# A change to a kernel

A Trainium2 kernel in Tile. Each change is traced through the code before it is run; then its result is given, and at the end why.

## The inputs

The reference program's inputs, by name, type and shape:

~~~text
L0_attn_x: float32 [2, 1024, 256]
L0_attn_Wq: float32 [256, 256]
L0_attn_Wk: float32 [256, 256]
L0_attn_Wv: float32 [256, 256]
L0_attn_Wo: float32 [256, 256]
L0_ffn_w_gate_up: float32 [2048, 256]
L0_ffn_w_down: float32 [256, 1024]
L1_attn_Wq: float32 [2048, 256]
L1_attn_Wk: float32 [512, 256]
L1_attn_Wv: float32 [512, 256]
L1_attn_Wo: float32 [256, 2048]
L1_attn_Wkc: float32 [32, 128]
L1_attn_Wgslc: float32 [16, 256]
L1_attn_Wgswa: float32 [16, 256]
L1_ffn_w_gate: float32 [1024, 256]
L1_ffn_w_up: float32 [1024, 256]
L1_ffn_w_down: float32 [256, 1024]
L2_attn_W_in: float32 [256, 4640]
L2_attn_b_in: float32 [4640]
L2_attn_conv_w: float32 [2560, 4]
L2_attn_conv_b: float32 [2560]
L2_attn_A_log: float32 [32]
L2_attn_D_param: float32 [32]
L2_attn_dt_bias: float32 [32]
L2_attn_norm_w: float32 [2048]
L2_attn_W_out: float32 [2048, 256]
L2_attn_b_out: float32 [256]
L2_attn_mup_vector: float32 [4640]
L2_ffn_w1: float32 [704, 256]
L2_ffn_w2: float32 [704, 256]
L2_ffn_w3: float32 [256, 704]
L3_attn_Ws: float32 [256, 32]
L3_attn_Wa: float32 [256, 32]
L3_attn_Wo: float32 [256, 256]
L3_attn_bo: float32 [256]
L3_ffn_router_w: float32 [256, 16]
L3_ffn_W1: float32 [16, 256, 512]
L3_ffn_W2: float32 [16, 512, 256]
~~~

## The kernel

This version passes the check below. Parts that the changes do not touch are left out, as marked.

~~~python
import math
from contextlib import ExitStack
import concourse.bass as bass
import concourse.tile as tile
from concourse import mybir
from concourse._compat import with_exitstack
F32, I32, U32 = mybir.dt.float32, mybir.dt.int32, mybir.dt.uint32
AF = mybir.ActivationFunctionType
ALU = mybir.AluOpType
AX = mybir.AxisListType
PSUM = bass.MemoryType.PSUM
P = 128
B, T, D = 2, 1024, 256
NT = B * T // P
NB = B * T // 512
TPB = 4
QT = T // P
NSLOT = 47
# ... lines 19 to 25 stand in the diff
    V, S, G, PE = nc.vector, nc.scalar, nc.gpsimd, nc.tensor
    keep = ctx.enter_context(tc.tile_pool(name="keep", bufs=1))
    ring = ctx.enter_context(tc.tile_pool(name="ring", bufs=7))
    dram = ctx.enter_context(tc.tile_pool(name="dram", bufs=1, space=bass.MemoryType.DRAM))
    def load(dst, src):
        nc.sync.dma_start(out=dst, in_=src)
    def slot(name):
        return ring.tile([P, 2048], F32, tag="w", name=name)
    def part(t, at, k, m):
        return t[:, at : at + k * m].rearrange("p (k m) -> p k m", k=k)
    def rows(src):
        return src.rearrange("(k p) m -> p k m", p=P)
    def kept(name, shape):
        return keep.tile(shape, F32, tag=name, name=name)
    cst = kept("cst", [P, C_COLS])
    load(cst, a["cst"])
    ident = cst[:, C_ID : C_ID + P]
    negmask = cst[:, C_NEG : C_NEG + P]
    gt = cst[:, C_GT : C_GT + P]
    le = cst[:, C_LE : C_LE + P]
    ones = cst[:, C_ONE : C_ONE + P]
    sel = cst[:, C_SEL : C_SEL + 135]
    xs = []
    xsrc = a["x"].rearrange("b (i p) d -> (b i) p d", p=P)
    for i in range(NT):
# ... lines 51 to 58 stand in the diff
        xns, xnT = [], []
        for blk in range(NB):
            mv = pool.tile([P, TPB, 2], F32, tag="mv", name=f"mv{layer}_{blk}", bufs=2)
            for t in range(TPB):
                st = pool.tile([P, 6], F32, tag="st", name=f"st{layer}_{blk}_{t}", bufs=2)
                V.bn_stats(st, xs[blk * TPB + t])
                V.bn_aggr(mv[:, t, :], st)
            sd = pool.tile([P, TPB], F32, tag="sd", name=f"sd{layer}_{blk}", bufs=2)
            S.activation(sd, mv[:, :, 1], AF.Sqrt, bias=eps_t)
            rs = pool.tile([P, TPB], F32, tag="rs", name=f"rs{layer}_{blk}", bufs=2)
            V.reciprocal(rs, sd)
            for t in range(TPB):
                i = blk * TPB + t
                xn = pool.tile([P, D], F32, tag="xn", name=f"xn{layer}_{i}", bufs=xn_bufs)
                V.tensor_scalar(
                    xn, xs[i], mv[:, t, 0:1], rs[:, t : t + 1], op0=ALU.subtract, op1=ALU.mult
                )
                xns.append(xn)
            xt = keep.tile([P, 2, 512], F32, tag=f"xnT{blk}", name=f"xnT{layer}_{blk}")
            for k in range(2):
                pt = psum.tile([P, TPB, P], F32, tag="A", name=f"ln_ps{layer}_{blk}_{k}")
                for t in range(TPB):
                    PE.transpose(pt[:, t, :], xns[blk * TPB + t][:, k * P : (k + 1) * P], ident)
                S.copy(xt[:, k, :], pt.rearrange("p t q -> p (t q)"))
            xnT.append(xt)
        return xns, xnT
    def tok(xnT, i, k):
        return xnT[i // TPB][:, k, (i % TPB) * P : (i % TPB + 1) * P]
    def mm(out_, lhsT, rhs, first, last):
        PE.matmul(out_, lhsT=lhsT, rhs=rhs, start=first, stop=last)
    def add_to_x(i, ps):
        V.tensor_tensor(xs[i], ps, xs[i], ALU.add)
    def psum_pool(name):
        return tc.tile_pool(name=name, bufs=2, space=PSUM, reuse_waits="tile")
    def work_pool(name):
        return tc.tile_pool(name=name, bufs=2, reuse_waits="tile")
    turn = [0]
    def evacuate(dst, src):
        turn[0] += 1
        if turn[0] % 2:
            S.copy(dst, src)
        else:
            V.tensor_copy(dst, src)
    def softmax(pool, sc, n, pr, total, name):
        V.tensor_tensor(sc[:, n - P : n], sc[:, n - P : n], negmask, ALU.add)
        nmax = pool.tile([P, 1], F32, tag="nmax", name=f"nmax{name}", bufs=4)
        V.tensor_reduce(nmax, sc[:, :n], axis=AX.X, op=ALU.max, negate=True)
        S.activation(pr, sc[:, :n], AF.Exp, bias=nmax, accum_out=total)
    def ffn(pool, psum, xnT, layer, nh, gate_w, up_w, down_w, func):
        for blk in range(NB):
            hs = []
            for h, n in enumerate(nh):
                gp = psum.tile([P, 512], F32, tag="A", name=f"g{layer}_{blk}_{h}")
                up = psum.tile([P, 512], F32, tag="S", name=f"u{layer}_{blk}_{h}")
# ... lines 113 to 121 left out
            for t in range(TPB):
                op = psum.tile([P, D], F32, tag="O", name=f"d{layer}_{blk}_{t}")
                for h, n in enumerate(nh):
                    mm(op, hs[h][:n, t * P : (t + 1) * P], down_w(h), h == 0, h == len(nh) - 1)
                add_to_x(blk * TPB + t, op)
    def load_swiglu(gu_src, down_src, layer):
        gu = [slot(f"gu{layer}_{k}") for k in range(2)]
        for k in range(2):
            load(gu[k], gu_src[k * P : (k + 1) * P, :])
        dn = part(slot(f"dn{layer}"), 0, 8, D)
        load(dn, rows(down_src))
        return gu, dn
    w0a, w0b = slot("w0a"), slot("w0b")
    wq0, wk0, wv0 = (part(w0a, 512 * n, 2, D) for n in range(3))
    wo0 = part(w0b, 0, 4, D)
    load(wq0, rows(a["L0_wq"]))
    load(wk0, rows(a["L0_wk"]))
# ... lines 139 to 148 left out
        _, xnT = norm(pool, psum, 0, 5)
    with work_pool("l0") as pool, tc.tile_pool(
        name="l0_ps", bufs=1, space=PSUM, reuse_waits="tile"
    ) as psum:
        tabs = pool.tile([P, 2, T], F32, tag="tabs", name="tabs0", bufs=1)
        load(tabs, a["L0_rope"])
        load(wv0, rows(a["L0_wv"]))
        gu0, dn0 = load_swiglu(a["L0_gu"], a["L0_dn"], 0)
        load(wo0, rows(a["L0_wo"]))
        dnf = dn0.rearrange("p h d -> p (h d)")
        S.activation(dnf, dnf, AF.Copy, scale=0.5)
        turned = [
            [dram.tile([2 * P, T], F32, tag=f"{what}{b}", name=f"{what}{b}") for what in ("qd", "kd")]
            for b in range(B)
        ]
        nms = [pool.tile([P, 4, 4, 32], F32, tag=f"nm{n}", name=f"nm0_{n}", bufs=1) for n in range(2)]
        for nm in nms:
            G.memset(nm, 0.0)
        acc = psum.tile([P, 2, 256], F32, tag="O", name="acc0")
        def banks(of, n_, name):
            return [of.tile([P, 512], F32, tag=f"{name}{n}", name=f"{name}{n}") for n in range(n_)]
# ... lines 170 to 175 left out
        def bank():
            free.append(free.pop(0))
            return free[-1]
        def rotary(b, w_, c):
# ... lines 180 to 188 left out
            V.tensor_tensor(rot, ps, tabs[:, 0, cols].unsqueeze(1).to_broadcast([P, 2, 256]), ALU.mult)
# ... lines 190 to 193 left out
            G.tensor_tensor(rot, rot, t2, ALU.add)
            load(turned[b][w_].rearrange("(n p) t -> p n t", n=2)[:, :, cols], rot)
        qk, os_, vs = {}, {}, {}
        def fetch(b, g):
            both = []
            for w_ in range(2):
                t_ = pool.tile([P, T], F32, tag="qk", name=f"qk{b}_{g}_{w_}", bufs=8)
                G.memset(t_, float(w_))
                for j in range(4):
                    load(t_[32 * j + 1 : 32 * j + 17, :], turned[b][w_].rearrange("(r h) t -> h r t", h=16)[4 * g + j])
                both.append(t_)
            qk[b, g] = both
        def values(b, j):
# ... lines 207 to 210 left out
            for t in range(2):
                v = pool.tile([P, 16 * 17 + 15], F32, tag="v", name=f"v0_{b}_{2 * j + t}", bufs=10)
                G.memset(v, 1.0)
# ... lines 214 to 218 left out
        def maxima(mx, b, g, qt, c, w):
# ... lines 220 to 224 left out
            if c + w == n:
                V.tensor_tensor(
                    mx[:, :, w - P : w], mx[:, :, w - P : w],
                    negmask.unsqueeze(1).to_broadcast([P, 4, P]), ALU.add,
                )
            dst = nms[g % 2][:, qt % 4, :, 0:1]
            if c == 0:
                V.tensor_reduce(dst, mx[:, :, :w], axis=AX.X, op=ALU.max, negate=True)
            else:
                m2 = pool.tile([P, 4, 1], F32, tag="m2", name=f"m2{b}{g}{qt}{c}", bufs=4)
                V.tensor_reduce(m2, mx[:, :, :w], axis=AX.X, op=ALU.max, negate=True)
                V.tensor_tensor(dst, dst, m2, ALU.min)
        def take_off(mx, b, g, h):
# ... lines 238 to 241 left out
            V.tensor_tensor(q[:, cols], mx[:, 0, :], q[:, cols], ALU.add)
        def scores(sc, b, pair, jp, qc, kb):
# ... lines 244 to 253 left out
            if kb >= 2 * qc:
                pm = pT.rearrange("p j g q -> p (j g) q")[:, :, :P]
                G.affine_select(
# ... lines 257 to 276 left out
        def divide(b, pair, jp, h):
# ... lines 278 to 285 left out
            G.tensor_copy(rx, rc.unsqueeze(2).to_broadcast([P, 16, 32]))
            def back():
# ... lines 288 to 292 left out
            return back
        def project(b, pair, qt):
            i = b * QT + qt
            yp = bank()[:, :D]
# ... lines 297 to 300 left out
        def hidden(blk, h):
# ... lines 302 to 309 left out
            V.scalar_tensor_tensor(th, th, 1.0, ps[:, 0], op0=ALU.add, op1=ALU.mult)
# ... lines 311 to 313 left out
        def down(blk, t):
            op = bank()[:, :D]
# ... lines 316 to 322 left out
        begun, soon, later = [], [], []
# ... lines 324 to 330 left out
        def fill(us):
            owed[0] += us
            while owed[0] > 0 and (begun or soon or later):
                cost, work = (begun or soon or later).pop(0)
# ... lines 335 to 350 left out
        pairs = [(b, pair) for b in range(B) for pair in range(2)]
# ... lines 352 to 365 left out
        def round_(n, mx, sc):
# ... lines 367 to 387 left out
            if waiting[0]:
                b, pair, jp, qc, kb, _ = waiting[0]
                keep_sums(b, pair, jp, qc, kb)
                if kb == 2 * qc + 1 and qc % 2:
                    def division(b=b, pair=pair, jp=jp, h=qc // 2):
                        back = divide(b, pair, jp, h)
                        soon.insert(0, (0.45, back))
                    soon.append((1.2, division))
                    if jp == 1:
                        for qt in range(4 * (qc // 2), 4 * (qc // 2) + 4):
                            soon.append((0.85, lambda b=b, pair=pair, qt=qt: project(b, pair, qt)))
                if (b, pair, jp, qc) == (0, 1, 1, 3) and kb % 2:
                    soon.insert(0, (1.7, lambda j=kb // 2: values(1, j)))
            waiting[0] = now
        def phase(name):
            return tc.tile_pool(name=name, bufs=1, space=PSUM, reuse_waits="tile")
        with phase("l0_open") as some:
            free[1:] = banks(some, 6, "open")
            opening()
            free[:] = [m0]
        with phase("l0_max") as xp:
            mx = xp.tile([P, 4, 512], F32, tag="X", name="mx0")
            with phase("l0_lead") as some:
                free[1:] = banks(some, 2, "lead")
                for n in range(LEAD):
                    round_(n, mx, None)
                while begun:
                    fill(1.7)
                free[:] = [m0]
            with phase("l0_sc") as yp:
                sc = yp.tile([P, 2, 2, 256], F32, tag="Y", name="sc0")
                for n in range(LEAD, len(second_pass) + LEAD + 1):
                    round_(n, mx, sc)
        while begun or soon or later:
            fill(10.0)
    tc.no_sync_barrier()
    w1q = [slot(f"w1q{k}") for k in range(2)]
    w1kv = slot("w1kv")
    w1o = [part(slot(f"w1o{k}"), 0, 8, D) for k in range(2)]
    for k in range(2):
        load(w1q[k], a["L1_wq"][k * P : (k + 1) * P, :])
    w1k, w1v = part(w1kv, 0, 2, 512), part(w1kv, 1024, 2, 512)
    load(w1k, rows(a["L1_wk"]))
    load(w1v, rows(a["L1_wv"]))
    for k in range(2):
        load(w1o[k], rows(a["L1_wo"][k * 1024 : (k + 1) * 1024, :]))
    w1g = kept("w1g", [P, 2, 32])
    load(w1g, rows(a["L1_wg"]))
# ... lines 436 to 445 stand in the diff
        name="l1_ps", bufs=1, space=PSUM, reuse_waits="tile"
    ) as psum:
        tabs = pool.tile([P, 2, T], F32, tag="tabs", name="tabs1", bufs=1)
        load(tabs, a["L1_rope"])
        gu1, dn1 = load_swiglu(a["L1_gu"], a["L1_dn"], 1)
        def pe(out_, lhsT, rhs, first, last):
            tc.keep_in_program_order(PE.matmul(out_, lhsT=lhsT, rhs=rhs, start=first, stop=last))
        def pe_t(out_, in_):
            tc.keep_in_program_order(PE.transpose(out_, in_, ident))
        m1 = psum.tile([P, 512], F32, tag="M", name="m1")
        free = [m1]
        def bank():
            free.append(free.pop(0))
            return free[-1]
        gate = pool.tile([P, NT, 16], F32, tag="gate", name="gate1", bufs=1)
        def gates1():
            gp = bank().rearrange("p (i c) -> p i c", i=NT)
            for i in range(NT):
                for k in range(2):
                    pe(gp[:, i], tok(xnT, i, k), w1g[:, k, :], k == 0, k == 1)
            sg = pool.tile([P, NT, 32], F32, tag="t2", name="sg1")
            S.activation(sg, gp, AF.Sigmoid)
            V.tensor_tensor(gate, sg[:, :, :16], sg[:, :, 16:], ALU.add)
        def rope(dst, ps, cols, name):
            V.tensor_tensor(dst, ps, tabs[:, 0, cols], ALU.mult)
            t2 = pool.tile([P, 512], F32, tag="t2", name=f"t2{name}")
            V.tensor_tensor(t2[0:64], ps[64:128], tabs[64:128, 1, cols], ALU.mult)
            V.tensor_tensor(t2[64:128], ps[0:64], tabs[0:64, 1, cols], ALU.mult)
            G.tensor_tensor(dst, dst, t2, ALU.add)
        groups = [(b, g) for b in range(B) for g in range(4)]
        kTs, qTs, vgs = {}, {}, {}
        def key(b, g, h):
            if (b, g) not in kTs:
                kTs[b, g] = pool.tile([P, T], F32, tag="k1", name=f"kT1_{b}_{g}")
            cols = slice(h * 512, (h + 1) * 512)
            kp = bank()
            for k in range(2):
                pe(kp, w1k[:, k, g * P : (g + 1) * P], xnT[2 * b + h][:, k, :], k == 0, k == 1)
            rope(kTs[b, g][:, cols], kp, cols, f"k{b}_{g}_{h}")
        def query(b, g, j, h):
# ... lines 486 to 507 left out
        def phase(name):
            return tc.tile_pool(name=name, bufs=1, space=PSUM, reuse_waits="tile")
# ... lines 510 to 515 left out
        with phase("l1_main") as main:
            def scores(b, g, qt, j):
# ... lines 518 to 520 left out
                sc = main.tile([P, T], F32, tag="S", name=f"sc{nm}", bufs=2)
# ... lines 522 to 530 left out
                G.tensor_scalar(
# ... lines 532 to 535 left out
            def outputs(b, g, qt, prs):
# ... lines 537 to 539 left out
                    tp = main.tile([P, 4, P], F32, tag="T", name=f"tp{nm}_{kb}", bufs=2)
# ... lines 541 to 558 left out
                def project(oT):
                    yp = bank()[:, :D]
# ... lines 561 to 572 left out
            def unit(make):
                nonlocal owed, since
                for _, work in early.pop(u, []):
# ... lines 576 to 582 left out
                if fills and owed > 0 and since > 2.2:
                    cost, work = fills.pop(0)
# ... lines 585 to 587 left out
                for _, work in late.pop(u, []):
                    work()
                return pr
            for n, (b, g) in enumerate(groups):
# ... lines 592 to 610 left out
                while due and due[-1] in fills:
                    fills.pop(0)[1]()
# ... lines 613 to 620 left out
    w2o = [part(slot(f"w2o{k}"), 0, 8, D) for k in range(2)]
    for k in range(2):
        load(w2x[k], a["L2_win"][k * P : (k + 1) * P, 2048:4096])
    load(w2r, rows(a["L2_win"][:, 4096:4640]))
    for k in range(2):
        load(w2z[k], a["L2_win"][k * P : (k + 1) * P, 0:2048])
    for k in range(2):
        load(w2o[k], rows(a["L2_wout"][k * 1024 : (k + 1) * 1024, :]))
    pf = rest2[:, 0 : 172]
    load(pf, a["L2_pf"])
# ... lines 631 to 633 left out
    load(pd, a["L2_ph"].partition_broadcast(P))
    bo2 = rest2[:, 172 : 428]
    load(bo2, a["L2_bout"].partition_broadcast(P))
    nwD = rest2[:, 428 : 460]
    load(nwD, a["L2_nwD"])
# ... lines 639 to 642 left out
        _, xnT = norm(pool, psum, 2, 5)
    with work_pool("l2") as pool, tc.tile_pool(
        name="l2_ps", bufs=2, space=PSUM, reuse_waits="tile"
    ) as psum:
# ... lines 647 to 652 left out
        V.tensor_tensor(tap3[:, 1], tap3[:, 1], cb, ALU.add)
# ... lines 654 to 656 left out
        for i in range(NT):
            G.tensor_tensor(xs[i], xs[i], bo2, ALU.add)
# ... lines 659 to 675 left out
        def tokens(blk):
# ... lines 677 to 680 left out
        def steps2(blk):
            xb, cols = tokens(blk)
# ... lines 683 to 687 left out
            def heads(row):
                return pd[:, row, :].unsqueeze(1).to_broadcast([P, 2, 32])
            u = small("u", blk)
            with tc.high_priority():
                V.tensor_tensor(u, dp, heads(0), ALU.add)
            V.tensor_tensor(u, u, heads(1), ALU.mult)
            V.tensor_tensor(u, u, heads(2), ALU.add)
# ... lines 695 to 705 left out
            for c in (15, 13, 11, 9, 7, 5, 3):
                V.scalar_tensor_tensor(s, s, 1.0 / c, w, op0=ALU.add, op1=ALU.mult)
            V.scalar_tensor_tensor(s, s, 1.0, z, op0=ALU.add, op1=ALU.mult)
            V.tensor_scalar_mul(s, s, 2.0)
            dt = small("dt", blk, bufs=2)
            V.scalar_tensor_tensor(
                dt.rearrange("p t h -> p (t h)"), uf, 0.0, s, op0=ALU.max, op1=ALU.add
            )
            dA = small("dA", blk, bufs=2)
            V.tensor_tensor(dA, dt, negA.unsqueeze(1).to_broadcast([P, 2, 32]), ALU.mult)
            V.tensor_scalar_max(dA, dA, NEG)
            dts[blk] = dt, dA
        def project(blk, f):
            xb, cols = tokens(blk)
# ... lines 720 to 735 left out
            if blk % PB == 0:
                G.memset(xp[:, :, 0:3], 0.0)
            else:
                G.tensor_copy(xp[:, :, 0:3], hist[:, f : f + 2, :])
# ... lines 740 to 749 left out
            G.tensor_copy(hist[:, f : f + 2, :], xp[:, :, 256:259])
            for n in range(2):
                for k in range(3):
                    c = 4 * (f + n) + k
                    V.scalar_tensor_tensor(
                        dst[:, n] if k == 2 else pp[:, n], xp[:, n, k : k + 256], cw[:, c : c + 1],
                        pp[:, n], op0=ALU.mult, op1=ALU.add,
# ... lines 757 to 761 left out
        def prepare(blk, t, hs, fill, now):
# ... lines 763 to 769 left out
            def decay(q, a):
                g = q + 4 * a
                dm = pool.tile([P, 4, P], F32, tag="dm", name=f"dm{nm}_{g}")
                G.tensor_tensor(
                    dm, le.unsqueeze(1).to_broadcast([P, 4, P]),
                    dAc[:, 4 * g : 4 * g + 4].unsqueeze(2).to_broadcast([P, 4, P]), ALU.mult,
# ... lines 776 to 781 left out
            def times_dt(q):
# ... lines 783 to 786 left out
                with tc.high_priority():
                    V.tensor_tensor(
                        xd.rearrange("p (a j) c -> p a j c", a=2),
                        tp.rearrange("p (a f) (h c) -> p a (f h) c", a=2, h=2),
                        by_quad(dt[:, t, :], q).unsqueeze(3).to_broadcast([P, 2, 4, 64]), ALU.mult,
                    )
                c["xd"][q] = xd
            def from_start(a):
                dAx = pool.tile([P, 4, 4, 32], F32, tag="dAx", name=f"dAx{nm}_{a}")
                src = dAc[:, 16 * a : 16 * a + 16].rearrange("p (g j) -> p j g", g=4)
                G.tensor_copy(dAx, src.unsqueeze(3).to_broadcast([P, 4, 4, 32]))
# ... lines 798 to 807 left out
                G.tensor_tensor(cd, cd, cT.unsqueeze(1).to_broadcast([P, 4, P]), ALU.mult)
# ... lines 809 to 821 left out
            def masked(q):
# ... lines 823 to 826 left out
                with tc.high_priority():
                    V.tensor_tensor(cp, cp, le.unsqueeze(1).to_broadcast([P, 2, P]), ALU.mult)
                    for a in range(2):
                        ml = c["ml"][q, a]
                        V.tensor_tensor(
                            ml, ml, cp[:, a, :].unsqueeze(1).to_broadcast([P, 4, P]), ALU.mult
# ... lines 833 to 852 left out
        def scan(blk, t, hs):
# ... lines 854 to 859 left out
            if not last:
                for q in qs:
                    xe = pool.tile([P, 8, 64], F32, tag="xe", name=f"xe{nm}_{q}")
                    G.tensor_tensor(
                        xe.rearrange("p (a j) c -> p a j c", a=2),
                        c["xd"][q].rearrange("p (a j) c -> p a j c", a=2),
                        by_quad(c["de"], q).unsqueeze(3).to_broadcast([P, 2, 4, 64]), ALU.mult,
# ... lines 867 to 871 left out
            for n, q in enumerate(qs):
# ... lines 873 to 878 left out
            if not first:
                for a in range(2):
                    for j in range(0, 4, 2):
                        for jj in (j, j + 1):
                            for n, q in enumerate(qs):
# ... lines 884 to 888 left out
            for n, q in enumerate(qs):
                for a in range(2):
                    for f in range(2):
                        y, g = quads[blk, q][:, 2 * a + f, ct], 2 * q + 8 * a + f
                        with tc.high_priority():
                            V.scalar_tensor_tensor(
                                y, y, Dp[:, g : g + 1], yps[n][:, a, f], op0=ALU.mult, op1=ALU.add
                            )
            if not last:
# ... lines 898 to 907 left out
                V.tensor_tensor(
                    sf, sf,
                    c["carry"][r].rearrange("p a j -> p (a j)").unsqueeze(2).to_broadcast([64, 8, 64]), ALU.mult,
                )
                with tc.high_priority():
                    V.tensor_tensor(sf, sp[r].rearrange("p a (h c) -> p (a h) c", h=4), sf, ALU.add)
        def gate(blk, f):
            xb, cols = tokens(blk)
# ... lines 916 to 925 left out
            G.tensor_tensor(y, y, zs, ALU.mult)
# ... lines 927 to 946 left out
        def output(blk, t, gs):
            op = bank("A", [P, 2, D], f"op2_{blk}_{t}_{gs[0]}")
            ct = slice(t * P, (t + 1) * P)
            for n, g in enumerate(gs):
# ... lines 951 to 955 left out
            for n, g in enumerate(gs):
                x = xs[2 * blk + t]
                with tc.high_priority():
                    V.scalar_tensor_tensor(
                        x, op[:, n], gates[blk][:, t, g : g + 1], x, op0=ALU.mult, op1=ALU.add
# ... lines 961 to 972 left out
        shapes = {"w1": (2, 704), "w2": (2, 704), "w3": (6, D)}
        ab, th = rest2[:, 696:699], rest2[:, 700:706].rearrange("p (w n) -> p w n", w=2)
        def fetch_ternary(*names):
            for name in names:
                k, m = shapes[name]
                wt = part(slot(f"q{name}"), 0, k, m)
                if name == "w3":
                    G.memset(wt[64:P, 5, :], 0.0)
                    load(wt[:, 0:5, :], rows(a["L2_w3"][0:640, :]))
                    load(wt[0:64, 5, :], a["L2_w3"][640:704, :])
                else:
                    load(wt, rows(a[f"L2_{name}"]))
                tern[name] = wt
        def sizes(n):
            V.tensor_reduce(
                ab[:, n : n + 1], tern[f"w{n + 1}"], axis=AX.XY, op=ALU.add, apply_absolute_value=True
            )
        def thresholds(ns, tp):
            pe(tp, ones, ab[:, ns], True, True)
            V.tensor_scalar(th[:, 0, ns], tp, 1.0 / (704 * 256), 1e-8, op0=ALU.mult, op1=ALU.add)
            V.tensor_scalar_mul(th[:, 1, ns], th[:, 0, ns], -0.5)
            V.tensor_scalar_mul(th[:, 0, ns], th[:, 0, ns], 0.5)
        def ternary(pool, n):
# ... lines 996 to 998 left out
            V.scalar_tensor_tensor(wf, wf, th[:, 0, n : n + 1], low, op0=ALU.is_gt, op1=ALU.subtract)
        for blk in range(N2 + 1):
            for i in range(4):
# ... lines 1002 to 1044 left out
                while new or other:
                    if new:
                        work.append(new.pop(0))
                    for _ in range(-(-len(other) // (len(new) + 1))):
                        work.append(other.pop(0))
# ... lines 1050 to 1052 left out
                    if i == 2:
                        work.append(lambda: silu(quads[nxt, 0]))
                    if i == 3:
                        work.insert(1, lambda: silu(quads[nxt, 1]))
                if blk < N2:
                    if i < 3:
                        after = (blk, (i + 1) // 2, (i + 1) % 2)
                    else:
                        after = (nxt, 0, 0) if nxt < N2 else None
                    share = len(work) // 5 or 1
                    def fill():
                        for _ in range(share):
                            if work:
                                work.pop(0)()
                    def now():
                        if blk % PB == 0 and i == 0 and blk:
                            V.memset(state, 0.0)
                        scan(blk, t, hs)
                    if after:
                        prepare(*after, fill, now)
                    else:
                        fill()
                        now()
                for w in work:
                    w()
    tc.no_sync_barrier()
    def pe(out_, lhsT, rhs, first, last):
        tc.keep_in_program_order(PE.matmul(out_, lhsT=lhsT, rhs=rhs, start=first, stop=last))
    def pe_t(out_, in_):
        tc.keep_in_program_order(PE.transpose(out_, in_, ident))
    osrc = out.rearrange("b (i p) d -> (b i) p d", p=P)
    with work_pool("l3") as pool, tc.tile_pool(
        name="l3_ps", bufs=2, space=PSUM, reuse_waits="tile"
    ) as shared:
        def bank(name):
            return shared.tile([P, 512], F32, tag="M", name=name)
        def one(tag, shape, dt=F32):
            return pool.tile(shape, dt, tag=tag, name=tag, bufs=1)
        w3sa = one("w3sa", [P, 2, 64])
        w3o = one("w3o", [P, 2, D])
        bo3 = one("bo3", [P, D])
# ... lines 1094 to 1100 stand in the diff
            G.memset(t_, 0.0)
        hot = one("hot", [P, 32, 16])
        tops = one("tops", [P, 2, NT])
        acc = one("acc", [P, 33, 16])
        V.memset(acc[:, 0, :], 0.0)
        posl = one("posl", [P, 32])
        def column(r, i):
            return i // TPB * 8 + r * TPB + i % TPB
        def normalise(blk):
            mv = pool.tile([P, TPB, 2], F32, tag="mv", name=f"mv3_{blk}")
            for t in range(TPB):
                st = pool.tile([P, 6], F32, tag="st", name=f"st3_{blk}_{t}")
                V.bn_stats(st, xs[blk * TPB + t])
                V.bn_aggr(mv[:, t, :], st)
            sd = pool.tile([P, TPB], F32, tag="sd", name=f"sd3_{blk}")
            S.activation(sd, mv[:, :, 1], AF.Sqrt, bias=eps_t)
            rs = pool.tile([P, TPB], F32, tag="rs", name=f"rs3_{blk}")
# ... lines 1118 to 1124 stand in the diff
            for t in range(TPB):
                i = blk * TPB + t
                G.tensor_tensor(xs[i], xs[i], bo3, ALU.add)
        def turned(blk, k):
            if k == 0:
                xnT3[blk] = keep.tile([P, 2, 512], F32, tag=f"xnT{blk}", name=f"xnT3_{blk}")
            pt = bank(f"ln3_{blk}_{k}")
            for t in range(TPB):
                pe_t(pt[:, t * P : (t + 1) * P], xns[blk * TPB + t][:, k * P : (k + 1) * P])
            S.copy(xnT3[blk][:, k, :], pt)
        idx = eidx.unsqueeze(1).to_broadcast([P, TPB, 16])
        def route(blk):
            rp = bank(f"rt{blk}")[:, : TPB * 16].rearrange("p (t e) -> p t e", t=TPB)
            for t in range(TPB):
                for k in range(2):
                    pe(rp[:, t], xnT3[blk][:, k, t * P : (t + 1) * P], wr[:, k, :], k == 0, k == 1)
            lg = pool.tile([P, TPB, 16], F32, tag="lg", name=f"lg{blk}")
            V.tensor_copy(lg, rp)
            for r in range(2):
                mx = tops[:, r, blk * TPB : (blk + 1) * TPB]
                wide = mx.unsqueeze(2).to_broadcast([P, TPB, 16])
                V.tensor_reduce(mx, lg, axis=AX.X, op=ALU.max)
                at = pool.tile([P, TPB, 16], F32, tag="at", name=f"at{blk}_{r}")
                V.tensor_tensor(at, lg, wide, ALU.is_equal)
                V.tensor_tensor(at, at, idx, ALU.mult)
                fi = pool.tile([P, TPB], F32, tag="fi", name=f"fi{blk}_{r}")
                V.tensor_reduce(fi, at, axis=AX.X, op=ALU.min)
                hm = hot[:, column(r, blk * TPB) : column(r, blk * TPB) + TPB, :]
                V.tensor_tensor(
                    hm, idx, fi.unsqueeze(2).to_broadcast([P, TPB, 16]), ALU.is_equal
                )
                if r == 0:
                    V.scalar_tensor_tensor(lg, hm, -3e38, lg, op0=ALU.mult, op1=ALU.add)
        def count(blk):
            cols = slice(blk * 8, blk * 8 + 8)
            hm = hot[:, cols, :]
            cp = bank(f"cnt{blk}")[:, :256].rearrange("p (w j e) -> p w j e", w=2, j=8)
            for w_, by in enumerate((ones, le)):
                pe(cp[:, w_].rearrange("p j e -> p (j e)"), by, hm.rearrange("p j e -> p (j e)"), True, True)
            for j in range(8):
                at = blk * 8 + j
                V.tensor_tensor(acc[:, at + 1, :], cp[:, 0, j], acc[:, at, :], ALU.add)
            place = pool.tile([P, 8, 16], F32, tag="place", name=f"place{blk}")
            V.tensor_tensor(place, cp[:, 1], acc[:, cols, :], ALU.add)
            V.tensor_tensor(place, place, hm, ALU.mult)
            V.tensor_reduce(posl[:, cols], place, axis=AX.X, op=ALU.add)
        posi = one("posi", [P, 32], U32)
        whoi = one("whoi", [P, NSLOT], I32)
        def places():
            ends = [one(f"ends{n}", [P, 8 + 16]) for n in range(2)]
            for n in range(2):
                V.memset(ends[n], 0.0)
            more = one("more", [P, 16, 16])
            V.tensor_tensor(
                more, acc[:, 32, :].unsqueeze(2).to_broadcast([P, 16, 16]),
                steps[:, 0:16].unsqueeze(1).to_broadcast([P, 16, 16]), ALU.is_gt,
            )
            nsl = one("nsl", [P, 16])
            V.tensor_reduce(nsl, more, axis=AX.X, op=ALU.add)
            V.tensor_copy(ends[0][:, 8:24], nsl)
            for n, by in enumerate((1, 2, 4, 8)):
                V.tensor_tensor(
                    ends[(n + 1) % 2][:, 8:24], ends[n % 2][:, 8:24], ends[n % 2][:, 8 - by : 24 - by],
                    ALU.add,
                )
            end = ends[0][:, 8:24]
            base = one("base", [P, 16])
            V.tensor_tensor(base, end, nsl, ALU.subtract)
            V.tensor_scalar(base, base, 128.0, -1.0, op0=ALU.mult, op1=ALU.add)
            first = one("first", [P, 32, 16])
            V.tensor_tensor(first, hot, base.unsqueeze(1).to_broadcast([P, 32, 16]), ALU.mult)
            pos = one("pos", [P, 32])
# ... lines 1197 to 1202 stand in the diff
                    past, steps[:, 16:].unsqueeze(2).to_broadcast([P, NSLOT, 16]),
                    end.unsqueeze(1).to_broadcast([P, NSLOT, 16]), ALU.is_ge,
                )
            )
            who = one("who", [P, NSLOT])
            V.tensor_reduce(who, past, axis=AX.X, op=ALU.add)
            V.tensor_scalar_min(who, who, 15.0)
            V.tensor_copy(whoi, who)
        def send():
            for i in range(NT):
                for r in range(2):
# ... lines 1214 to 1220 stand in the diff
        def shares():
            p2 = one("p2", [P, NT])
            V.tensor_tensor(p2, tops[:, 1], tops[:, 0], ALU.subtract)
            S.activation(p2, p2, AF.Exp)
            p1 = one("p1", [P, NT])
            V.tensor_scalar_add(p1, p2, 1.0)
            V.reciprocal(p1, p1)
            V.tensor_tensor(p2, p2, p1, ALU.mult)
            return p1, p2
        def state_action(b, h):
            cols = slice(h * 512, (h + 1) * 512)
            pp = bank(f"sa{b}_{h}")
            for k in range(2):
                pe(pp[:64], w3sa[:, k, :], xnT3[2 * b + h][:, k, :], k == 0, k == 1)
            S.activation(sTs[b][0:32, cols], pp[0:32], AF.Copy, scale=1.0 / math.sqrt(32.0))
            S.copy(aTs[b][0:32, cols], pp[32:64])
        xws = {}
        def values(i):
            vp = bank(f"xw{i}")[:, :D]
            for k in range(2):
                pe(vp, tok(xnT3, i, k), w3o[:, k, :], k == 0, k == 1)
            xws[i] = one(f"xw{i}", [P, D])
            S.copy(xws[i], vp)
        def attend(b, ps, wp, qts):
            prs, ahead = {}, list(qts)
            def scores():
                qt = ahead.pop(0)
                n, i = (qt + 1) * P, b * QT + qt
                sc = ps.tile([P, T], F32, tag="S", name=f"sc3_{i}")
                for c in range(0, n, 512):
                    cols = slice(c, min(c + 512, n))
                    pe(sc[:, cols], sTs[b][:, qt * P : n], aTs[b][:, cols], True, True)
                pr = wp.tile([P, T], F32, tag="pr3", name=f"pr3_{i}", bufs=3)
                total = wp.tile([P, 1], F32, tag="total3", name=f"total3_{i}", bufs=4)
                softmax(wp, sc, n, pr[:, :n], total, f"3_{i}")
                r = wp.tile([P, 1], F32, tag="r3", name=f"r3_{i}", bufs=4)
                V.reciprocal(r, total)
                prs[qt] = pr, r
            scores()
            yield
            scores()
            yield
            for qt in qts:
                i = b * QT + qt
                pr, r = prs.pop(qt)
                made = {}
                def turn(c):
                    m = min(4, qt + 1 - c)
                    tp = ps.tile([P, 4, P], F32, tag="T", name=f"tp3_{i}_{c}")
                    for kb in range(m):
                        pe_t(tp[:, kb, :], pr[:, (c + kb) * P : (c + kb + 1) * P])
                    made[c] = wp.tile([P, 4, P], F32, tag="pT3", name=f"pT3_{i}_{c}", bufs=3)
# ... lines 1273 to 1279 left out
                op = bank(f"op3_{i}")[:, :D]
# ... lines 1281 to 1287 left out
                V.scalar_tensor_tensor(xs[i], op, r, xs[i], op0=ALU.mult, op1=ALU.add)
# ... lines 1289 to 1291 left out
        ) as psum:
            load(w3sa, rows(a["L3_wsa"]))
            load(w3o, rows(a["L3_wo"]))
            load(wr, rows(a["L3_router"]))
            load(bo3, a["L3_bo"].partition_broadcast(P))
            load(eidx, a["eidx"].partition_broadcast(P))
            load(steps, a["steps"].partition_broadcast(P))
            nh = [P] * 5 + [64]
            hs = {}
            def gated(blk, h):
                n, hc = nh[h], slice(h * P, h * P + nh[h])
                gp = psum.tile([P, 512], F32, tag="G", name=f"g2_{blk}_{h}")
# ... lines 1304 to 1311 left out
            def down(blk, t):
                op = psum.tile([P, D], F32, tag="O", name=f"d2_{blk}_{t}")
                for h, n in enumerate(nh):
# ... lines 1315 to 1321 left out
            for blk in range(NB):
                for h in range(6):
# ... lines 1324 to 1326 left out
                            down(blk - 1, t)
                        normalise(blk - 1)
                        beside = [
                            lambda k=k, blk=blk: turned(blk - 1, k) for k in range(2)
                        ] + [lambda blk=blk: route(blk - 1), lambda blk=blk: count(blk - 1)]
                    elif h > 1 and beside:
                        beside.pop(0)()
            last = NB - 1
            for h in range(2):
                state_action(0, h)
            for t in range(TPB):
                down(last, t)
            normalise(last)
            for i in range(4):
                values(i)
            for k in range(2):
                turned(last, k)
            for i in range(4, 6):
                values(i)
            route(last)
            state_action(1, 0)
            for i in range(6, 10):
                values(i)
            count(last)
            places()
            send()
            state_action(1, 1)
            for i in range(10, NT):
                values(i)
        with work_pool("l3w") as wp:
            with tc.tile_pool(name="at0_ps", bufs=2, space=PSUM, reuse_waits="tile") as psum:
                for _ in attend(0, psum, wp, range(QT)):
                    pass
                p1, p2 = shares()
                for _ in attend(1, psum, wp, range(4)):
                    pass
            with tc.tile_pool(name="moe_ps", bufs=2, space=PSUM, reuse_waits="tile") as psum:
                w1s, w2s, xgTs, ehs = {}, {}, {}, {}
                def fetch(s):
                    ex = nc.sync.value_load(whoi[0:1, s : s + 1], min_val=0, max_val=15)
                    we = slot(f"we{s}")
# ... lines 1368 to 1376 stand in the diff
                    tp = psum.tile([P, 2, P], F32, tag="X", name=f"xgp{s}")
                    for k in range(2):
# ... lines 1379 to 1384 stand in the diff
                        for k in range(2):
                            pe(hp[:, h, :], w1s[s][:, k, h * P : (h + 1) * P], xgTs[s][:, k, :], k == 0, k == 1)
                    ehs[s] = wp.tile([P, 4, P], F32, tag="eh", name=f"eh{s}", bufs=3)
                    S.activation(ehs[s], hp, AF.Silu)
                def back(s):
                    op = psum.tile([P, D], F32, tag="E", name=f"eo{s}")
                    for h in range(4):
# ... lines 1392 to 1398 stand in the diff
                    rows_of(s)
                for s in range(NSLOT + 2):
                    if s + 3 < NSLOT:
                        rows_of(s + 3)
                    if s + 6 < NSLOT:
                        fetch(s + 6)
                    if s < NSLOT:
                        tokens(s)
                    if 0 <= s - 1 < NSLOT:
                        up(s - 1)
# ... lines 1409 to 1427 stand in the diff
                    collect(i)
def _constants():
    import numpy as np
    f = np.float32
    r = np.arange(P)
    cst = np.zeros((P, C_COLS), f)
    cst[:, C_ID : C_ID + P] = np.eye(P)
    cst[:, C_NEG : C_NEG + P] = np.where(r[None, :] > r[:, None], NEG, 0.0)
    cst[:, C_GT : C_GT + P] = r[:, None] > r[None, :]
# ... lines 1437 to 1442 stand in the diff
    rope0 = np.stack([np.repeat(np.cos(ang), 16, 0), np.repeat(np.sin(ang), 16, 0)], 1).astype(f)
    inv = (f(1.0) / np.power(f(10000.0), np.arange(0, P, 2, dtype=f) / f(P))).astype(f)
    ang = (pos[:, None] * inv[None, :]).astype(f).astype(np.float64).T
    rope1 = np.stack(
        [
            np.concatenate([np.cos(ang), np.cos(ang)], 0),
            np.concatenate([np.sin(ang), -np.sin(ang)], 0),
        ],
        1,
    ).astype(f)
    eidx = (np.arange(16, dtype=f) - 16.0).astype(f)
    steps = np.concatenate([np.arange(16) * 128, np.arange(NSLOT)]).astype(f)
    return {"cst": cst, "L0_rope": rope0, "L1_rope": rope1, "eidx": eidx, "steps": steps}
def _laid_out(i):
    import numpy as np
    i = {k: np.asarray(v) for k, v in i.items()}
    c = np.ascontiguousarray
    def halves(w):
        return w.reshape(16, 2, 8, D).transpose(1, 2, 0, 3).reshape(256, D).T
    wo = np.zeros((16, 32, D), np.float32)
    wo[:, 1:17] = i["L0_attn_Wo"].T.reshape(2, 2, 2, 2, 16, D).transpose(0, 2, 3, 1, 4, 5).reshape(16, 16, D)
    win, b_in, mup = i["L2_attn_W_in"], i["L2_attn_b_in"], i["L2_attn_mup_vector"]
    by_tile = lambda v: v.reshape(-1, P).T
    taps = i["L2_attn_conv_w"].reshape(20, P, 4).transpose(1, 0, 2).reshape(P, 80)
    a = {
        "x": i["L0_attn_x"],
        "L0_wq": halves(i["L0_attn_Wq"]),
        "L0_wk": halves(i["L0_attn_Wk"]),
        "L0_wv": i["L0_attn_Wv"].T,
        "L0_wo": wo.reshape(512, D),
        "L0_gu": i["L0_ffn_w_gate_up"].T,
        "L0_dn": i["L0_ffn_w_down"].T,
        "L1_wq": i["L1_attn_Wq"].T,
        "L1_wk": i["L1_attn_Wk"].T,
        "L1_wv": i["L1_attn_Wv"].T,
        "L1_wo": i["L1_attn_Wo"].T,
        "L1_wg": np.concatenate([i["L1_attn_Wgslc"], i["L1_attn_Wgswa"]], 0).T,
        "L1_gu": np.concatenate([i["L1_ffn_w_gate"], i["L1_ffn_w_up"]], 0).T,
        "L1_dn": i["L1_ffn_w_down"].T,
        "L2_win": win,
        "L2_wout": i["L2_attn_W_out"],
        "L2_pf": np.concatenate(
# ... lines 1485 to 1492 left out
        "L2_ph": np.stack([b_in[4608:], mup[4608:], i["L2_attn_dt_bias"], i["L2_attn_A_log"]]),
        "L2_nwD": np.concatenate(
            [by_tile(i["L2_attn_norm_w"]), by_tile(np.repeat(i["L2_attn_D_param"], 64))], 1
# ... lines 1496 to 1500 left out
        "L3_wsa": np.concatenate([i["L3_attn_Ws"], i["L3_attn_Wa"]], 1),
# ... lines 1502 to 1508 left out
def kernel(**inputs):
# ... lines 1510 to 1518 left out
    out = nc.dram_tensor("out_0", (B, T, D), F32, kind="ExternalOutput").ap()
    with tile.TileContext(nc) as tc:
        kernel_body(tc, args, out)
    return _run(nc, [arrays], core_ids=[0]).results[0]["out_0"]
~~~

## The check

Each version is built for the chip and then run in the instruction-level simulator with its race detector on. The run must end, and the outputs must be finite and agree with the reference within bounds. A version can fail by a data race, a semaphore race, a deadlock, NaN or inf, wrong values, a read of memory that it has not written, or a refusal by the build. The simulator fills memory that was never written with NaN and refuses most reads of bytes that still belong to an earlier tile. Tile gives a tile its slot at its first write; tiles of one tag take their slots in the order in which the code first writes them, while other ready work may be reordered; a deadlock over slots is found when the kernel is built.

## Change 1, to the kernel above

~~~diff
--- before.py
+++ after.py
@@ -19,7 +19,9 @@
 EPS = 1e-5
 NEG = -1e30
 C_ID, C_NEG, C_GT, C_LE, C_ONE, C_SEL = 0, 128, 256, 384, 512, 640
-C_COLS = 776
+C_ROW, C_NONE = 776, 778
+C_COLS = C_NONE + NSLOT
+ROW = D + 2
 @with_exitstack
 def kernel_body(ctx: ExitStack, tc: tile.TileContext, a: dict, out: bass.AP):
     nc = tc.nc
@@ -51,8 +53,8 @@
         xt = kept(f"x{i}", [P, D])
         nc.scalar.dma_start(out=xt, in_=xsrc[i])
         xs.append(xt)
-    sent = dram.tile([NSLOT * P, D], F32, tag="sent", name="sent")
-    done = dram.tile([NSLOT * P, D], F32, tag="done", name="done")
+    sent = dram.tile([NSLOT * P, ROW], F32, tag="sent", name="sent")
+    done = dram.tile([2 * B * T + NSLOT * P, D], F32, tag="done", name="done")
     eps_t = kept("eps", [P, 1])
     V.memset(eps_t, EPS)
     def norm(pool, psum, layer, xn_bufs):
@@ -436,10 +438,12 @@
     with work_pool("l1n") as pool, psum_pool("l1n_ps") as psum:
         none = pool.tile([P, D], F32, tag="none", name="none", bufs=1)
         G.memset(none, 0.0)
-        nc.scalar.dma_start(
-            out=sent.rearrange("(s p) d -> p s d", p=P),
-            in_=none.unsqueeze(1).to_broadcast([P, NSLOT, D]),
-        )
+        nowhere = pool.tile([P, NSLOT, 2], F32, tag="nowhere", name="nowhere", bufs=1)
+        G.memset(nowhere, -P)
+        G.tensor_copy(nowhere[:, :, 0], cst[:, C_NONE : C_NONE + NSLOT])
+        slots = sent.rearrange("(s p) d -> p s d", p=P)
+        nc.scalar.dma_start(out=slots[:, :, :D], in_=none.unsqueeze(1).to_broadcast([P, NSLOT, D]))
+        nc.scalar.dma_start(out=slots[:, :, D:], in_=nowhere)
         V.tensor_scalar_mul(w1k, w1k, 1.0 / math.sqrt(128.0))
         _, xnT = norm(pool, psum, 1, 5)
     with work_pool("l1") as pool, tc.tile_pool(
@@ -1094,7 +1098,10 @@
         wr = one("wr", [P, 2, 16])
         eidx = one("eidx", [P, 16])
         steps = one("steps", [P, 16 + NSLOT])
-        xns, xnT3 = {}, {}
+        xna = one("xna", [P, NT, ROW])
+        xns, xnT3 = {i: xna[:, i, :D] for i in range(NT)}, {}
+        for i in range(NT):
+            G.tensor_scalar_add(xna[:, i, D : D + 1], cst[:, C_ROW : C_ROW + 1], float(i * P))
         sTs = [one(f"sT{b}", [P, T]) for b in range(B)]
         aTs = [one(f"aT{b}", [P, T]) for b in range(B)]
         for t_ in sTs + aTs:
@@ -1118,7 +1125,6 @@
             V.reciprocal(rs, sd)
             for t in range(TPB):
                 i = blk * TPB + t
-                xns[i] = one(f"xn{i}", [P, D])
                 (G if t % 2 and blk < NB - 1 else V).tensor_scalar(
                     xns[i], xs[i], mv[:, t, 0:1], rs[:, t : t + 1], op0=ALU.subtract, op1=ALU.mult
                 )
@@ -1197,6 +1203,10 @@
             V.tensor_reduce(pos, first, axis=AX.X, op=ALU.add)
             V.tensor_tensor(pos, pos, posl, ALU.add)
             V.tensor_copy(posi, pos)
+            V.tensor_copy(
+                xna[:, :, D + 1].rearrange("p (b t) -> p b t", b=NB),
+                pos.rearrange("p (b r t) -> p b r t", b=NB, r=2)[:, :, 0, :],
+            )
             past = one("past", [P, NSLOT, 16])
             tc.keep_in_program_order(
                 V.tensor_tensor(
@@ -1214,7 +1224,7 @@
                     j = column(r, i)
                     it = G.indirect_dma_start(
                         out=sent, out_offset=bass.IndirectOffsetOnAxis(ap=posi[:, j : j + 1], axis=0),
-                        in_=xns[i], in_offset=None, bounds_check=NSLOT * P - 1, oob_is_err=False,
+                        in_=xna[:, i, :], in_offset=None, bounds_check=NSLOT * P - 1, oob_is_err=False,
                     )
                     tc.declare_no_dep(it.ins, group="sends", reason="rows of different places")
                     tc.add_to_no_dep_group("sends", it.ins)
@@ -1368,9 +1378,9 @@
                     w1s[s], w2s[s] = part(we, 0, 2, 512), part(we, 1024, 4, D)
                     load(w1s[s], a["L3_W1"][bass.ds(ex, 1)].rearrange("e (k p) m -> p (e k) m", p=P))
                     load(w2s[s], a["L3_W2"][bass.ds(ex, 1)].rearrange("e (k p) m -> p (e k) m", p=P))
-                xgs = {}
+                xgs, rows3 = {}, {}
                 def rows_of(s):
-                    xgs[s] = wp.tile([P, D], F32, tag="xg", name=f"xg{s}", bufs=5)
+                    xgs[s] = wp.tile([P, ROW], F32, tag="xg", name=f"xg{s}", bufs=6)
                     load(xgs[s], sent[s * P : (s + 1) * P, :])
                 def tokens(s):
                     xg = xgs.pop(s)
@@ -1379,6 +1389,16 @@
                         pe_t(tp[:, k, :], xg[:, k * P : (k + 1) * P])
                     xgTs[s] = wp.tile([P, 2, P], F32, tag="xgT", name=f"xgT{s}", bufs=3)
                     V.tensor_copy(xgTs[s], tp)
+                    row = wp.tile([P, 1], F32, tag="row", name=f"row{s}", bufs=4)
+                    G.tensor_scalar(
+                        row, xg[:, D + 1 : D + 2], cst[:, C_ROW : C_ROW + 1], float(s * P),
+                        op0=ALU.subtract, op1=ALU.is_equal,
+                    )
+                    G.tensor_scalar(
+                        row, row, float(B * T), xg[:, D : D + 1], op0=ALU.mult, op1=ALU.add
+                    )
+                    rows3[s] = wp.tile([P, 1], U32, tag="rowi", name=f"rowi{s}", bufs=4)
+                    G.tensor_copy(rows3[s], row)
                 def up(s):
                     hp = psum.tile([P, 4, P], F32, tag="H", name=f"hp{s}")
                     for h in range(4):
@@ -1392,7 +1412,12 @@
                         pe(op, ehs[s][:, h, :], w2s[s][:, h, :], h == 0, h == 3)
                     y = wp.tile([P, D], F32, tag="ey", name=f"ey{s}", bufs=4)
                     V.tensor_copy(y, op)
-                    G.dma_start(out=done[s * P : (s + 1) * P, :], in_=y)
+                    it = G.indirect_dma_start(
+                        out=done, out_offset=bass.IndirectOffsetOnAxis(ap=rows3.pop(s)[:, 0:1], axis=0),
+                        in_=y, in_offset=None, bounds_check=2 * B * T + NSLOT * P - 1, oob_is_err=False,
+                    )
+                    tc.declare_no_dep(it.ins, group="results", reason="rows of different places")
+                    tc.add_to_no_dep_group("results", it.ins)
                 for s in range(6):
                     fetch(s)
                 for s in range(3):
@@ -1409,19 +1434,15 @@
                     if s - 2 >= 0:
                         back(s - 2)
             with tc.tile_pool(name="at1_ps", bufs=2, space=PSUM, reuse_waits="tile") as psum:
+                ways = done[: 2 * B * T, :].rearrange("(r i p) d -> p i r d", r=2, p=P)
                 def collect(i):
-                    for r, pr_ in enumerate((p1, p2)):
-                        y = wp.tile([P, D], F32, tag="back", name=f"back{i}_{r}", bufs=8)
-                        j = column(r, i)
-                        G.indirect_dma_start(
-                            out=y, out_offset=None, in_=done,
-                            in_offset=bass.IndirectOffsetOnAxis(ap=posi[:, j : j + 1], axis=0),
-                            bounds_check=NSLOT * P - 1, oob_is_err=False,
+                    y = wp.tile([P, 2, D], F32, tag="back", name=f"back{i}", bufs=6)
+                    load(y, ways[:, i])
+                    for r, pr_ in enumerate((p2, p1)):
+                        V.scalar_tensor_tensor(
+                            xs[i], y[:, r], pr_[:, i : i + 1], xs[i], op0=ALU.mult, op1=ALU.add
                         )
-                        V.scalar_tensor_tensor(
-                            xs[i], y, pr_[:, i : i + 1], xs[i], op0=ALU.mult, op1=ALU.add
-                        )
-                    load(osrc[i], xs[i])
+                    nc.scalar.dma_start(out=osrc[i], in_=xs[i])
                 for _ in attend(1, psum, wp, range(4, QT)):
                     pass
                 for i in range(NT):
@@ -1437,6 +1458,8 @@
     cst[:, C_LE : C_LE + P] = r[:, None] <= r[None, :]
     cst[:, C_ONE : C_ONE + P] = 1.0
     cst[:, C_SEL + 7] = 1.0
+    cst[:, C_ROW] = r
+    cst[:, C_NONE:] = 2 * B * T + P * np.arange(NSLOT)[None, :] + r[:, None]
     pos = np.arange(T, dtype=f)
     inv = (f(1.0) / np.power(f(10000.0), np.arange(8, dtype=f) / f(8))).astype(f)
     ang = (pos[:, None] * inv[None, :]).astype(f).astype(np.float64).T
~~~

### Trace

1. The hunks, in diff order.
   - Constants: `C_ROW` 776, `C_NONE` 778, `C_COLS` 778 + 47 = 825, `ROW` 258.
   - DRAM: `sent` becomes [6016, 258]; `done` becomes [4096 + 6016, 256] = [10112, 256].
   - l1n: new tile `nowhere` [P, 47, 2], and two scalar-queue DMAs fill `sent`.
   - l3: one `xna` [P, 16, 258] replaces sixteen `xn{i}` tiles; column 256 is written at once.
   - `normalise` loses its allocation.
   - `places`: a strided copy of `pos` into column 257.
   - `send`: source is `xna[:, i, :]`.
   - `rows_of`: `xg` is 258 wide, bufs 5 to 6.
   - `tokens`: tags `row` and `rowi`, bufs 4, with GpSimd arithmetic.
   - `back`: the plain store becomes an indirect scatter with group "results".
   - `collect`: two gathers become one plain load, tag `back` [P, 2, 256], bufs 6; the output store moves to the scalar queue.
   - `_constants`: two new fills.

2. Constants. `sel` covers 640 to 774, so 776 is free. `cst[:, C_ROW] = r` gives partition p the value p. `cst[:, C_NONE:]` has 47 columns, and `2 * B * T + P * np.arange(NSLOT)[None, :] + r[:, None]` is [128, 47]. Column 0 holds 4096 + p; column 46 holds 9984 + p, at most 10111. The last row of `done` is 10111. Every value is an exact fp32 integer.

3. Initial fill of `sent`. `G.memset(nowhere, -P)` writes all 94 elements per partition, then `G.tensor_copy(nowhere[:, :, 0], ...)` overwrites the even ones; both go through the same partitions. `slots[:, :, :D]` is [128, 47, 256] from a broadcast source, which the Trainium skill allows (a source may repeat). `slots[:, :, D:]` is [128, 47, 2]. Columns 0–255 and 256–257 make 258, so each row is whole before any send. The HWDGE descriptors number at most 128 × 47 = 6016 runs over 16 engines, 376 each, far below 65,535.

4. `xna` writers. Is any element of a sent row unwritten? Columns 0–255 come from `normalise` through `xns[i] = xna[:, i, :D]`, for blocks 0 to 3. Column 256 comes from `G.tensor_scalar_add(xna[:, i, D : D + 1], cst[:, C_ROW : C_ROW + 1], float(i * P))`: i = 0 gives p, i = 7 gives 896 + p, i = 15 gives 1920 + p. Column 257 comes from the copy in `places()`, called before `send()`. All 258 are covered, and the dependencies sit on one tile. `turned` slices the same 256 columns as before.

5. Index order in the column-257 copy. `column(r, i)` is `i // 4 * 8 + r * 4 + i % 4`, hence layout (b r t). Selecting r = 0 gives [P, 4, 4]. For i = 6 the source is b 1, t 2, column 10, and `column(0, 6)` = 8 + 0 + 2 = 10. The destination index b·4 + t is 6. It is read after `V.tensor_tensor(pos, pos, posl, ALU.add)`, so the value is final and equals the row that `posi` sends to.

6. Row arithmetic in `tokens`. Slot s, partition p receives token k with first-choice place f. The first instruction computes (f − p) == 128·s, which is f == 128·s + p. A first-choice copy gives 1, so `row` = 2048 + k; a second-choice copy gives 0, so `row` = k, because the two places of a token differ. An empty row gives −128 − p against 128·s ≥ 0, never equal, so `row` = 4096 + 128·s + p. Both operands lie in SBUF, so GpSimd may touch them. One pointer scalar and one immediate per instruction leaves no dtype pair to clash.

7. Are the targets unique within one DMA? Tokens 0–2047 and 2048–4095 are hit once per choice, and the empties are distinct by s and p. So declaring no dependency among the "results" writes is true of the data. The bound 2·2048 + 6016 − 1 = 10111 keeps every index.

8. Does every row 0–4095 get written before `collect`? Slots needed are at most 4096/128 + 15 = 47, so no pair is dropped and all 4096 are stored. The group label removes edges between members; the printed use with "sends" is followed by `load(xgs[s], sent[...])`, a reader outside the group. `load(y, ways[:, i])` is the same kind of reader of `done`.

9. Indices made by GpSimd and then read by the GpSimd queue's DMA. The skill warns that consecutive Pool instructions are no barrier between Q7 cores: descriptors come from a pair of cores, while `rowi` is written by all eight. A completion wait is therefore needed. `rows3[s]` is a tracked tile read as a DMA operand, and the framework supplies all semaphores, treating engine and DMA as separate clocks. That closes it; the old `posi` offsets relied on the same tracking of the offset operand.

10. Slots. At trip s: `tokens(s)`, `up(s-1)`, `back(s-2)`. At s = 0 one `rowi` is live; at s = 20, rows 18, 19 and 20, three of four; the last trip, s = 48, pops 46. `row` dies within its trip. `xg`: trip 0 has 0 to 3 live, four of six. On the Pool queue, `tokens(s)` needs `rowi` of s − 4, whose scatter was written at trip s − 2. No cycle appears.

11. `collect`. `"(r i p) d -> p i r d"` with r = 2, p = 128 gives i = 16. `ways[:, i]` at (p, r) is row 2048·r + 128·i + p. Slice r = 0 is the second choice, r = 1 the first; `enumerate((p2, p1))` weights them accordingly, and `shares` gives `p1` to the top. The store on the scalar queue follows the tracked writes of `xs[i]`.

12. Space, in bytes per partition for the last phase.
   - Ring 7 × 8192 = 57344.
   - Kept: xs 16384, xnT 16384, cst 3300, w1g 256, eps 4 = 36328.
   - l3 singles 64884 (xna 16512, sT and aT 16384, xw 16384, the rest 15604); doubled tags 2256.
   - l3w: pr3 12288, pT3 6144, xg 6192, xgT 3072, eh 6144, ey 4096, back 12288, small 80 = 50304.
   
   The sum is 211116, against about 208 KiB. Rounding each tile to 32 bytes adds 884, giving 212000, with about 800 left. The growth is about 5.5 KB. Left-out lines may hold further kept or l3 tiles, so the total is a lower figure; a refusal for space is possible but is not shown by the printed lines.

13. Weighing. Values, row maps, coverage, slot life and operand legality close. The riskiest new access is the scatter into `done` with freshly computed `rowi`; it closes by the tracked offset operand `rows3.pop(s)[:, 0:1]` and by the distinct rows of step 7. The remaining doubt is the narrow space margin of step 12. The forecast is a pass, with a space refusal as the main alternative.

Verdict before the run: it passes the check (chance of passing: 77 in 100).

### Result

The version passed the check.

## Why change 1 passed

A near version failed with a data race:

~~~text
RaceCondition: Single-core race (core 0)
WRITE(done_98) without proper synchronization with prior op WRITE(done_98) that updates DMASW3_49 to 160, but this WRITE only waited on DMASW3_49 >= 144. Both are SDMA packets (numbered per (queue, engine) ring, over the whole run, in the order their producers registered them): prior is packet #75 on SWDGE queue 0 (qPoolDynamic) engine 0; current is packet #76 on SWDGE queue 0 (qPoolDynamic) engine 0: same ring (engine 0), but no packet from #75 up to (not including) #76 carries DMB or WB, and a bit on the later packet itself orders nothing before it. Remedy: DMB or WB on the earlier packet (o [cut]
[cut]
~~~

From that version to this one:

~~~diff
--- before.py
+++ after.py
@@ -20,6 +20,6 @@
 NEG = -1e30
 C_ID, C_NEG, C_GT, C_LE, C_ONE, C_SEL = 0, 128, 256, 384, 512, 640
-C_ROW = 776
-C_COLS = 778
+C_ROW, C_NONE = 776, 778
+C_COLS = C_NONE + NSLOT
 ROW = D + 2
 @with_exitstack
@@ -55,5 +55,5 @@
         xs.append(xt)
     sent = dram.tile([NSLOT * P, ROW], F32, tag="sent", name="sent")
-    done = dram.tile([3 * B * T + P, D], F32, tag="done", name="done")
+    done = dram.tile([2 * B * T + NSLOT * P, D], F32, tag="done", name="done")
     eps_t = kept("eps", [P, 1])
     V.memset(eps_t, EPS)
@@ -437,11 +437,12 @@
     load(w1g, rows(a["L1_wg"]))
     with work_pool("l1n") as pool, psum_pool("l1n_ps") as psum:
-        none = pool.tile([P, ROW], F32, tag="none", name="none", bufs=1)
+        none = pool.tile([P, D], F32, tag="none", name="none", bufs=1)
         G.memset(none, 0.0)
-        G.tensor_scalar_add(none[:, D : D + 1], cst[:, C_ROW : C_ROW + 1], 2.0 * B * T)
-        nc.scalar.dma_start(
-            out=sent.rearrange("(s p) d -> p s d", p=P),
-            in_=none.unsqueeze(1).to_broadcast([P, NSLOT, ROW]),
-        )
+        nowhere = pool.tile([P, NSLOT, 2], F32, tag="nowhere", name="nowhere", bufs=1)
+        G.memset(nowhere, -P)
+        G.tensor_copy(nowhere[:, :, 0], cst[:, C_NONE : C_NONE + NSLOT])
+        slots = sent.rearrange("(s p) d -> p s d", p=P)
+        nc.scalar.dma_start(out=slots[:, :, :D], in_=none.unsqueeze(1).to_broadcast([P, NSLOT, D]))
+        nc.scalar.dma_start(out=slots[:, :, D:], in_=nowhere)
         V.tensor_scalar_mul(w1k, w1k, 1.0 / math.sqrt(128.0))
         _, xnT = norm(pool, psum, 1, 5)
@@ -1414,7 +1415,7 @@
                     it = G.indirect_dma_start(
                         out=done, out_offset=bass.IndirectOffsetOnAxis(ap=rows3.pop(s)[:, 0:1], axis=0),
-                        in_=y, in_offset=None, bounds_check=3 * B * T + P - 1, oob_is_err=False,
+                        in_=y, in_offset=None, bounds_check=2 * B * T + NSLOT * P - 1, oob_is_err=False,
                     )
-                    tc.declare_no_dep(it.ins, group="results", reason="rows of different tokens and choices")
+                    tc.declare_no_dep(it.ins, group="results", reason="rows of different places")
                     tc.add_to_no_dep_group("results", it.ins)
                 for s in range(6):
@@ -1459,4 +1460,5 @@
     cst[:, C_SEL + 7] = 1.0
     cst[:, C_ROW] = r
+    cst[:, C_NONE:] = 2 * B * T + P * np.arange(NSLOT)[None, :] + r[:, None]
     pos = np.arange(T, dtype=f)
     inv = (f(1.0) / np.power(f(10000.0), np.arange(8, dtype=f) / f(8))).astype(f)
~~~

The riskiest place is the scatter of `y` into `done`. `declare_no_dep` with group "results" leaves the scatters unordered, so no two slots may write the same row.

The lines that keep this true are `cst[:, C_NONE:] = 2 * B * T + P * np.arange(NSLOT)[None, :] + r[:, None]` and the `nowhere` tile that carries it into column 256 of `sent`. An empty place p of slot s gets row 4096 + 128·s + p, one of 6016 rows that no other place uses. Tokens take rows 0 to 4095, once per choice.

In the near version every slot was filled from one `none` tile holding 4096 + p. The 4096 stored rows leave 1920 of the 6016 places empty, and these had only 128 rows to aim at, so empty places p of different slots aimed at the same row while the label denied any order. The message fits: a WRITE of `done_98` waited for 144 where the prior WRITE raises the semaphore to 160, both on the Pool queue. It names no slots, but the places that hold tokens have distinct rows in both versions, and the scatters of the two versions differ only in the rows of empty places, so the pair met at empty places.

The deciding rule comes from the message and the code. The skill agrees that DMAs on one queue are not ordered. `ways` reads only rows 0 to 4095, so the near version's clash probably spoils no output on a chip; not run.

The trace in hindsight. Step 7 decided it: "the empties are distinct by s and p". Its question says "within one DMA", but its count also covers different DMAs, which is what the label needs. The sums recount: 211116 bytes, 884 of rounding, about 800 left. Step 12 rested on left-out lines; the pass settles that the kernel fits. Step 8 took the label's effect on a reader outside the group by analogy with "sends"; the pass supports it in the simulator. Step 9's closing parallel with `posi` is weak, since VectorE writes `posi` while GpSimd writes `rowi`; the tracked operand carries that step.

To carry over. When scatters are declared free of dependencies, list the target rows of the unused places as well as the real ones, and check that no two scatters share a row, even one that nobody reads.
